# A change to a kernel

A Trainium2 kernel in raw Bass. Each change is traced through the code before it is run; then its result is given, and at the end why.

## The inputs

The reference program's inputs, by name, type and shape:

~~~text
L0_attn_x: float32 [4, 2048, 512]
L0_attn_ln_g: float32 [512]
L0_attn_ln_b: float32 [512]
L0_attn_W_qkv: float32 [512, 1536]
L0_attn_b_qkv: float32 [1536]
L0_attn_W_gate: float32 [512, 512]
L0_attn_b_gate: float32 [512]
L0_attn_W_proj: float32 [512, 512]
L0_attn_b_proj: float32 [512]
L0_ffn_U1: float32 [512, 128]
L0_ffn_V1: float32 [128, 2048]
L0_ffn_b1: float32 [2048]
L0_ffn_U2: float32 [2048, 128]
L0_ffn_V2: float32 [128, 512]
L0_ffn_b2: float32 [512]
~~~

## The kernel

This version passes the check below. Parts that the changes do not touch are left out, as marked.

~~~python
import concourse.bass as bass
from concourse import mybir
from contextlib import ExitStack
F32 = mybir.dt.float32
F32R = mybir.dt.float32r
ALU = mybir.AluOpType
ACT = mybir.ActivationFunctionType
AX = mybir.AxisListType
P = 128
BATCHES = 4
SEQ = 2048
DM = 512
HEAD = 32
DFF = 2048
RANK = 128
KT = DM // P
HPG = P // HEAD
FT = DFF // P
PAIRS = FT // 2
CHUNKS = BATCHES * SEQ // P
POSITIONS = SEQ // P
GROUP = 2 * P
GROUPS = CHUNKS // 2
EPS = 1e-5
NH = DM // HEAD
class Chunk:
    def __init__(self, p, off):
        self.p, self.off = p, off
        self.slot = off % 4
        self.half = off % 2
        m = 4 * p + off if isinstance(p, int) else None
        self.exists = m is None or 0 <= m < CHUNKS
        self.first = m is not None and m < BATCHES
        self.row = (p + off // 4) * P
    def done(self, per=1, i=1):
        return self.p * (4 * per) + (per * self.off + i)
    def dmas(self):
        return self.p * 16 + 16 * (self.off // 4 + 1)
class Group:
    def __init__(self, p, off):
        self.p, self.off = p, off
        g = 2 * p + off if isinstance(p, int) else None
        self.exists = g is None or 0 <= g < GROUPS
    def done(self, per=1, i=1):
        return self.p * (2 * per) + (per * self.off + i)
    def chunk(self, a):
        return Chunk(self.p, 2 * self.off + a)
def wait(eng, sem, value):
    if isinstance(value, int) and value <= 0:
        return
    eng.wait_ge(sem, value)
def is_last(p):
    return isinstance(p, int) and p == POSITIONS
def steps(eng, step):
    for p in (0, 1):
        for b in range(4):
            step(p, b)
    with eng.Fori(2, POSITIONS - 1) as p:
        for b in range(4):
            step(p, b)
    for p in (POSITIONS - 1, POSITIONS):
        for b in range(4):
            step(p, b)
def block_kernel(nc, x, ln_g, ln_b, w_qkv, b_qkv, w_gate, b_gate, w_proj, b_proj,
                 u1, v1, b1, u2, v2, b2, out, carry_dram):
    ctx = ExitStack()
    with ctx:
        def sb(name, shape, dt=F32):
            return ctx.enter_context(nc.sbuf_tensor(name, shape, dt))
        def sb_over(name, over, shape, dt):
            with nc.sbuf_tensor(name, shape, F32) as first:
                pass
            return first, sb(over, shape, dt)
        def sem(name):
            return ctx.enter_context(nc.semaphore(name))
# ... lines 76 to 81 left out
        GATE, KEY, QUERY, VALUE = range(4)
        bias = sb("bias", [P, 4, DM])
        bias_proj = sb("bias_proj", [P, DM])
        bias_out = sb("bias_out", [P, DM])
        cols = sb("cols", [P, FT + 2 * KT])
        b1_cols, g_cols, lnb_cols = cols[:, 0:FT], cols[:, FT:FT + KT], cols[:, FT + KT:FT + 2 * KT]
        causal_r = sb("causal", [P, P], F32R)
        causal = causal_r[:, :].bitcast(F32)
        ident = sb("ident", [P, P])
        minus_half, eps_col = sb("minus_half", [P, 1]), sb("eps_col", [P, 1])
        xs = sb("xs", [P, 4, DM])
        x1s = sb("x1s", [P, 4, DM])
        zs = sb("zs", [P, DM])
        gate = sb("gate", [P, DM])
        keys = sb("keys", [P, 2, DM])
        values = sb("values", [P, 2, DM])
        queries = sb("queries", [P, DM])
        query_t, key_hi = sb_over("query_t", "key_hi", [P, DM], F32R)
        query_t = query_t[:, :].rearrange("p (k n) -> p k n", k=KT)
        key_lo = sb("key_lo", [P, DM], F32R)
        key_sums = sb("key_sums", [P, DM])
        vector_rows = gate[0:FT + 2 * KT, 0:P]
        stats, moments = sb("stats", [P, 4, 6]), sb("moments", [P, 4, 2])
        small = sb("small", [P, 4, 6])
        stats1, moments1 = sb("stats1", [P, 6]), sb("moments1", [P, 2])
        small1 = sb("small1", [P, 2])
        gate_sum, gate_scale = sb("gate_sum", [P, 1]), sb("gate_scale", [P, 2])
        den = sb("den", [P, 3, NH])
        zt_hi, zt_lo = sb("zt_hi", [P, KT, P], F32R), sb("zt_lo", [P, KT, P], F32R)
        key_t_hi, key_t_lo = sb("key_t_hi", [P, KT, P], F32R), sb("key_t_lo", [P, KT, P], F32R)
        ot_hi, ot_lo = key_t_hi, key_t_lo
        query_bd_hi = sb("query_bd_hi", [P, KT, HPG, P], F32R)
        query_bd_lo = sb("query_bd_lo", [P, KT, HPG, P], F32R)
        state_bd = sb("state_bd", [P, 4, KT, P])
        probs = sb("probs", [P, 2, HPG * P])
        x1t_hi, x1t_lo = sb("x1t_hi", [P, KT, GROUP], F32R), sb("x1t_lo", [P, KT, GROUP], F32R)
        pt_hi, pt_lo = sb("pt_hi", [P, GROUP], F32R), sb("pt_lo", [P, GROUP], F32R)
        qt_hi, qt_lo = pt_hi, pt_lo
        h_hi = sb("h_hi", [P, 2, 2 * GROUP], F32R)
        h_full, h_lo = sb_over("h_full", "h_lo", [P, 2, 2 * GROUP], F32R)
        lnb_wide = probs[:, 0, :].rearrange("p (k n) -> p k n", k=KT)
        def bank(name):
            return ctx.enter_context(nc.psum_tensor(name, [P, DM], F32))
        ps_a = bank("ps_a")
        ps_b = bank("ps_b")
        ps_t = bank("ps_t")
        ps_c = bank("ps_c")
        ps_d = bank("ps_d")
        ps_h = [bank("ps_h0"), bank("ps_h1")]
        ps_q = bank("ps_q")
        names = """vectors_turned cols_ready stage_hi stage_lo stage_bias consts_pool state_zero query_zero
            biases late_biases vectors wide bias_ready
            x_stats x_small z_ready xb_ready tz_done zt_hi_ready zt_ready
            gate_done gate_evac gate_sig gate_scale_ready
            key_done key_steps key_ready key_hi_ready key_lo_ready
            query_done query_steps query_ready value_done value_ready
            sums_done den_steps tk_done key_t_hi_ready key_t_ready tq_done query_t_ready
            query_bd_hi_ready query_bd_ready
            scores_done probs_ready state_done state_ready ot_done ot_hi_ready ot_ready
            y_done x1_steps x1_small z1_ready x1b_ready tx_done x1t_hi_ready x1t_ready
            p_done pt_hi_ready pt_ready h_done h_full_ready h_hi_ready h_lo_ready
            qacc_done qt_hi_ready qt_ready result_done result_ready carry_in""".split()
        s = {n: sem(n) for n in names}
        x_in = [sem(f"x_in{i}") for i in range(4)]
        stored = [sem(f"stored{i}") for i in range(4)]
        carry_out = [sem(f"carry_out{i}") for i in range(4)]
        stage_in = [sem(f"stage_in{i}") for i in range(6)]
        wq_v = w_qkv.rearrange("(k p) n -> k p n", p=P)
        wg_v = w_gate.rearrange("(k p) n -> k p n", p=P)
        tiles = [(wg_v[k, :, :], wx_hi[:, k, GATE, :], wx_lo[:, k, GATE, :], None, None) for k in range(KT)]
        for group, third in ((KEY, 1), (QUERY, 0), (VALUE, 2)):
            tiles += [(wq_v[k, :, third * DM:(third + 1) * DM], wx_hi[:, k, group, :],
                       wx_lo[:, k, group, :], k, group) for k in range(KT)]
        wp_v = w_proj.rearrange("(k p) n -> k p n", p=P)
        tiles += [(wp_v[k, :, :], wp_hi[:, k, :], wp_lo[:, k, :], None, None) for k in range(KT)]
        flat = "p k n -> p (k n)"
        tiles.append((u1.rearrange("(k p) n -> p k n", p=P), u1_hi[:, :, :].rearrange(flat),
                      u1_lo[:, :, :].rearrange(flat), None, None))
        for i in range(FT // 4):
            four = slice(4 * i, 4 * i + 4)
            tiles.append((v1[:, i * DM:(i + 1) * DM], v1_hi[:, four, :].rearrange(flat),
                          v1_lo[:, four, :].rearrange(flat), None, None))
        for i in range(FT // 4):
            four = slice(4 * i, 4 * i + 4)
            tiles.append((u2[i * DM:(i + 1) * DM, :].rearrange("(k p) n -> p k n", p=P),
                          u2_hi[:, four, :].rearrange(flat), u2_lo[:, four, :].rearrange(flat), None, None))
        tiles.append((v2, v2_hi[:, :], v2_lo[:, :], None, None))
        FIRST = 4 * KT
        early_tiles = range(FIRST, FIRST + 3)
        late_tiles = [range(FIRST + 3, FIRST + 9), range(FIRST + 9, FIRST + 12), range(FIRST + 12, len(tiles))]
        def stage(t):
            i = t % 6
            return x1s[:, i, :] if i < 4 else h_full[:, i - 4, :]
        with_bias = [t for t, tile in enumerate(tiles) if tile[4] is not None]
        bias_order = [KEY, QUERY, VALUE]
        bias_banks = [ps_c, ps_d, ps_h[0]]
        block = ctx.enter_context(nc.Block())
        @block.sync
        def _(sp):
            def load_x(c):
                if not c.exists:
                    return
                wait(sp, s["x1_steps"], Chunk(c.p, c.off - 4).done(3, 1))
                sp.dma_start(xs[:, c.slot, :], x[c.slot, bass.ds(c.row, P), :]).then_inc(x_in[c.slot], 16)
            def store(c):
                sp.wait_ge(s["result_ready"], c.done())
                sp.dma_start(out[c.slot, bass.ds(c.row, P), :], x1s[:, c.slot, :]).then_inc(stored[c.slot], 16)
            at = 0
            for v, k in ((b1, FT), (ln_g, KT), (ln_b, KT)):
                sp.dma_start(vector_rows[at:at + k, :], v.rearrange("(k p) -> k p", p=P))\
                    .then_inc(s["vectors"], 16)
                at += k
            def load_tiles(ts):
                for t in ts:
                    src, slot = tiles[t][0], stage(t)
                    if t >= 6:
                        sp.wait_ge(s["stage_lo"], t - 5)
                        used = sum(w <= t - 6 for w in with_bias)
                        if used:
                            sp.wait_ge(s["stage_bias"], used)
                    dst = slot if len(src.shape) == 2 else slot.rearrange("p (k n) -> p k n", k=src.shape[1])
                    sp.dma_start(dst, src).then_inc(stage_in[t % 6], 16)
            load_x(Chunk(0, 0))
# ... lines 205 to 209 left out
            def step(p, b):
# ... lines 211 to 218 left out
                if c.exists:
                    sp.wait_ge(s["den_steps"], c.done(6, 2))
                    sp.dma_start(carry_dram[c.slot:c.slot + 1, :], key_sums[P - 1:P, :])\
                        .then_inc(carry_out[c.slot], 16)
                after = Chunk(p, b + 1)
                if after.exists and not after.first:
                    sp.wait_ge(carry_out[c.slot], c.dmas())
                    sp.dma_start(key_sums[:, :], carry_dram[after.slot:after.slot + 1, :].broadcast_to([P, DM]))\
                        .then_inc(s["carry_in"], 16)
                load_x(Chunk(p, b + 3))
# ... lines 229 to 233 left out
        def _(pool):
            E = nc.gpsimd
# ... lines 236 to 249 left out
            def tiny(out_, a, b, op, sem_):
                E.tensor_tensor(out_, a, b, op).then_inc(sem_, 1)
            def small_stats(c):
                if not c.exists:
                    return
                var, r, done = moments[:, c.slot, 1:2], small[:, c.slot, :], s["x_small"]
                pool.wait_ge(s["x_stats"], c.done(2, 2))
                wait(pool, s["value_ready"], Chunk(c.p, c.off - 4).done())
                tiny(r[:, 0:1], var, eps_col[:, :], ALU.add, done)
                pool.wait_ge(done, c.done(6, 1))
# ... lines 260 to 268 left out
            def add_bias(c):
                if c.exists:
                    pool.wait_ge(s["z_ready"], c.done())
                    E.tensor_tensor(xs[:, c.slot, :], xs[:, c.slot, :], bias_proj[:, :], ALU.add)\
                        .then_inc(s["xb_ready"], 1)
            pool.wait_ge(s["consts_pool"], 7)
# ... lines 275 to 278 left out
            def h_tail(g, i):
                pool.wait_ge(s["h_hi_ready"], g.done(PAIRS, i + 1))
                E.tensor_tensor(h_lo[:, i % 2, :], h_full[:, i % 2, :], h_hi[:, i % 2, :].bitcast(F32),
                                ALU.subtract).then_inc(s["h_lo_ready"], 1)
            def step(p, b):
# ... lines 284 to 286 left out
                if d.exists:
                    pool.wait_ge(s["z1_ready"], d.done())
                    E.tensor_tensor(x1s[:, d.slot, :], x1s[:, d.slot, :], bias_out[:, :], ALU.add)\
                        .then_inc(s["x1b_ready"], 1)
                if c.exists:
                    if c.first:
                        pool.wait_ge(s["query_zero"], 2)
                    if d.exists:
# ... lines 295 to 299 left out
                    for j in range(HPG):
                        rows = slice(HEAD * j, HEAD * (j + 1))
                        pool.wait_ge(s["query_bd_hi_ready"], c.done(HPG, j + 1))
                        if j:
                            pool.wait_ge(s["query_bd_ready"], c.done(HPG, j))
                        E.tensor_tensor(query_bd_lo[rows, :, j, :], query_t[rows, :, :],
                                        query_bd_hi[rows, :, j, :].bitcast(F32), ALU.subtract)\
                            .then_inc(s["query_bd_ready"], 1)
                    pool.wait_ge(s["query_bd_ready"], c.done(HPG, HPG))
                if ffn.exists and b % 2 == 0 and not is_last(p):
                    h_tail(ffn, pairs[0])
                if n.exists:
# ... lines 312 to 316 left out
                    E.tensor_tensor(queries[:, :], queries[:, :], eps_wide, ALU.add)\
                        .then_inc(s["query_ready"], 1)
                if ffn.exists and not is_last(p):
                    if b % 2:
                        h_tail(ffn, pairs[0])
                    h_tail(ffn, pairs[1])
                add_bias(Chunk(p, b + 1))
                if n.exists:
                    pool.wait_ge(s["key_hi_ready"], n.done())
                    E.tensor_tensor(key_lo[:, :], keys[:, n.half, :], key_hi[:, :].bitcast(F32),
                                    ALU.subtract).then_inc(s["key_lo_ready"], 1)
                if ffn.exists and not is_last(p):
                    h_tail(ffn, pairs[2])
                    h_tail(ffn, pairs[3])
# ... lines 331 to 339 left out
        def _(act):
            E = nc.scalar
            act.dma_start(bias[:, GATE, :], b_gate.rearrange("(a n) -> a n", a=1).broadcast_to([P, DM]))\
                .then_inc(s["biases"], 16)
            act.wait_ge(s["vectors_turned"], 1)
            E.activation(cols[:, :], ps_q[:, 0:FT + 2 * KT], ACT.Copy).then_inc(s["cols_ready"], 1)
            act.wait_ge(s["cols_ready"], 1)
            def z_head(c):
                if c.exists:
                    act.wait_ge(s["tz_done"], c.done())
                    E.activation(zt_hi[:, :, :].rearrange(flat), ps_t[:, :], ACT.Copy)\
                        .then_inc(s["zt_hi_ready"], 1)
            def tile_heads(ts):
                for t in ts:
                    _, hi, _, k, _ = tiles[t]
                    act.wait_ge(stage_in[t % 6], 16 * (t // 6 + 1))
                    scale = 1.0 if k is None else g_cols[:, k:k + 1]
                    E.activation(hi, stage(t), ACT.Copy, scale=scale).then_inc(s["stage_hi"], 1)
# ... lines 358 to 361 left out
            for group, third in ((KEY, 1), (QUERY, 0), (VALUE, 2)):
                act.dma_start(bias[:, group, :], b_row[:, third * DM:(third + 1) * DM].broadcast_to([P, DM]))\
                    .then_inc(s["biases"], 16)
            tile_heads(range(6, FIRST))
            act.dma_start(bias_proj[:, :], b_proj.rearrange("(a n) -> a n", a=1).broadcast_to([P, DM]))\
                .then_inc(s["late_biases"], 16)
            act.dma_start(bias_out[:, :], b2.rearrange("(a n) -> a n", a=1).broadcast_to([P, DM]))\
                .then_inc(s["late_biases"], 16)
            def gelu(g, i):
                act.wait_ge(s["h_done"], g.done(PAIRS, i + 1))
                for a in range(2):
                    last = E.activation(h_full[:, i % 2, a * GROUP:(a + 1) * GROUP],
                                        ps_h[i % 2][:, a * GROUP:(a + 1) * GROUP], ACT.Gelu_apprx_tanh,
                                        bias=b1_cols[:, 2 * i + a:2 * i + a + 1])
                last.then_inc(s["h_full_ready"], 1)
            def step(p, b):
                n, c, d = Chunk(p, b), Chunk(p, b - 1), Chunk(p, b - 2)
                ffn = Group(p, (b - 3) // 2) if b % 2 else Group(p, (b - 4) // 2)
                pairs = range(4) if b % 2 else range(4, 8)
                if c.exists:
                    act.wait_ge(s["tq_done"], c.done())
                    E.activation(query_t.rearrange(flat), ps_t[:, :], ACT.Copy)\
                        .then_inc(s["query_t_ready"], 1)
                if n.exists:
                    act.wait_ge(s["gate_evac"], n.done())
                    E.activation(gate[:, :], gate[:, :], ACT.Sigmoid, accum_out=gate_sum[:, :])\
                        .then_inc(s["gate_sig"], 1)
                if isinstance(p, int) and 4 * p + b == 0:
                    tile_heads(early_tiles)
                if d.exists:
                    act.wait_ge(s["tx_done"], d.done())
                    E.activation(x1t_hi[:, :, d.half * P:(d.half + 1) * P],
                                 ps_t[:, :].rearrange("p (k n) -> p k n", k=KT), ACT.Copy)\
                        .then_inc(s["x1t_hi_ready"], 1)
                if c.exists:
                    if c.first:
                        act.wait_ge(s["query_zero"], 2)
                    act.wait_ge(s["query_t_ready"], c.done())
                    for j in range(HPG):
                        rows = slice(HEAD * j, HEAD * (j + 1))
                        E.activation(query_bd_hi[rows, :, j, :], query_t[rows, :, :], ACT.Copy)\
                            .then_inc(s["query_bd_hi_ready"], 1)
                if c.exists:
                    act.wait_ge(s["tk_done"], c.done())
                    E.activation(key_t_hi[:, :, :].rearrange(flat), ps_t[:, :], ACT.Copy)\
                        .then_inc(s["key_t_hi_ready"], 1)
                if b % 2 and ffn.exists:
                    act.wait_ge(s["p_done"], ffn.done())
                    E.activation(pt_hi[:, :], ps_c[:, 0:GROUP], ACT.Copy).then_inc(s["pt_hi_ready"], 1)
                if ffn.exists and b % 2 == 0:
                    gelu(ffn, pairs[0])
                if ffn.exists and b % 2:
                    gelu(ffn, pairs[0])
                if ffn.exists:
                    gelu(ffn, pairs[1])
                if n.exists:
                    act.wait_ge(s["key_ready"], n.done())
                    if c.exists:
                        act.wait_ge(s["scores_done"], c.done(KT, 2))
                        act.wait_ge(s["query_bd_ready"], c.done(HPG, HPG))
                    E.activation(key_hi[:, :], keys[:, n.half, :], ACT.Copy).then_inc(s["key_hi_ready"], 1)
                if ffn.exists:
                    gelu(ffn, pairs[2])
                if c.exists:
                    act.wait_ge(s["ot_done"], c.done())
                    E.activation(ot_hi[:, :, :].rearrange(flat), ps_b[:, :], ACT.Copy)\
                        .then_inc(s["ot_hi_ready"], 1)
                z_head(Chunk(p, b + 1))
                if ffn.exists:
                    gelu(ffn, pairs[3])
                    if b % 2 == 0:
                        act.wait_ge(s["qacc_done"], ffn.done())
                        E.activation(qt_hi[:, :], ps_q[:, 0:GROUP], ACT.Copy).then_inc(s["qt_hi_ready"], 1)
                if isinstance(p, int) and 4 * p + b < 3:
                    tile_heads(late_tiles[b])
            steps(act, step)
        @block.vector
        def _(dve):
            E = nc.vector
            def x_stats_wait(c):
                if c.exists:
                    dve.wait_ge(x_in[c.slot], c.dmas())
                    wait(dve, s["x_small"], Chunk(c.p, c.off - 4).done(6, 6))
            def x_stats(c):
                if c.exists:
                    E.bn_stats(stats[:, c.slot, :], xs[:, c.slot, :]).then_inc(s["x_stats"], 1)
            def x_moments(c):
                if c.exists:
                    E.bn_aggr(moments[:, c.slot, :], stats[:, c.slot, :]).then_inc(s["x_stats"], 1)
            def x_norm(c):
                if c.exists:
                    dve.wait_ge(s["x_small"], c.done(6, 2))
                    before = Chunk(c.p, c.off - 3)
                    if before.exists:
                        dve.wait_ge(s["tx_done"], before.done())
                    E.tensor_scalar(zs[:, :], xs[:, c.slot, :], moments[:, c.slot, 0:1], small[:, c.slot, 1:2],
                                    ALU.subtract, ALU.mult).then_inc(s["z_ready"], 1)
            for half in (query_bd_hi, query_bd_lo):
                E.memset(half[:, :, :, :].rearrange("p k j n -> p (k j n)").bitcast(F32), 0.0)\
                    .then_inc(s["query_zero"], 1)
            E.memset(state_bd[:, :, :, :].rearrange("p b k n -> p (b k n)"), 0.0).then_inc(s["state_zero"], 1)
            def first_stats(m):
                x_stats_wait(Chunk(0, m))
                x_stats(Chunk(0, m))
                dve.wait_ge(s["x_stats"], 2 * m + 1)
                x_moments(Chunk(0, m))
            first_stats(0)
            x_norm(Chunk(0, 0))
            dve.wait_ge(s["cols_ready"], 1)
            def z_tail(c):
                if c.exists:
                    dve.wait_ge(s["zt_hi_ready"], c.done())
                    E.tensor_tensor(zt_lo[:, :, :].rearrange(flat), ps_t[:, :],
                                    zt_hi[:, :, :].rearrange(flat).bitcast(F32), ALU.subtract)\
                        .then_inc(s["zt_ready"], 1)
            def tile_tails(ts):
                for t in ts:
                    _, hi, lo, k, _ = tiles[t]
                    dve.wait_ge(s["stage_hi"], t + 1)
                    if k is None:
                        E.tensor_tensor(lo, stage(t), hi.bitcast(F32), ALU.subtract)\
                            .then_inc(s["stage_lo"], 1)
                    else:
                        E.scalar_tensor_tensor(out=lo, in0=stage(t), scalar=g_cols[:, k:k + 1],
                                               in1=hi.bitcast(F32), op0=ALU.mult, op1=ALU.subtract)\
                            .then_inc(s["stage_lo"], 1)
# ... lines 488 to 499 left out
            def squared_relu(n, done, chain, ps, group, dst, between=lambda: None):
                dve.wait_ge(done, n.done())
                E.scalar_tensor_tensor(out=dst, in0=ps[:, :], scalar=small[:, n.slot, 4:5],
                                       in1=bias[:, group, :], op0=ALU.mult, op1=ALU.add).then_inc(chain, 1)
                dve.wait_ge(chain, n.done(3, 1))
                E.scalar_tensor_tensor(out=dst, in0=dst, scalar=gate_scale[:, 1:2], in1=gate[:, :],
                                       op0=ALU.mult, op1=ALU.mult).then_inc(chain, 1)
                between()
                dve.wait_ge(chain, n.done(3, 2))
                E.scalar_tensor_tensor(out=dst, in0=dst, scalar=0.0, in1=dst, op0=ALU.max, op1=ALU.mult)\
                    .then_inc(chain, 1)
            def h_head(g, i, tail=False):
                dve.wait_ge(s["h_full_ready"], g.done(PAIRS, i + 1))
                E.tensor_copy(h_hi[:, i % 2, :], h_full[:, i % 2, :]).then_inc(s["h_hi_ready"], 1)
                if tail:
                    dve.wait_ge(s["h_hi_ready"], g.done(PAIRS, i + 1))
                    dve.wait_ge(s["h_lo_ready"], g.done(PAIRS, i))
                    E.tensor_tensor(h_lo[:, i % 2, :], h_full[:, i % 2, :], h_hi[:, i % 2, :].bitcast(F32),
                                    ALU.subtract).then_inc(s["h_lo_ready"], 1)
            def step(p, b):
# ... lines 520 to 523 left out
                def x1t_tail():
                    if d.exists:
                        dve.wait_ge(s["x1t_hi_ready"], d.done())
                        part = slice(d.half * P, (d.half + 1) * P)
                        E.tensor_tensor(x1t_lo[:, :, part], ps_t[:, :].rearrange("p (k n) -> p k n", k=KT),
                                        x1t_hi[:, :, part].bitcast(F32), ALU.subtract).then_inc(s["x1t_ready"], 1)
                if n.exists:
                    dve.wait_ge(s["gate_done"], n.done())
                    E.tensor_tensor(gate[:, :], ps_b[:, :], bias[:, GATE, :], ALU.add)\
                        .then_inc(s["gate_evac"], 1)
                    dve.wait_ge(s["gate_sig"], n.done())
# ... lines 535 to 546 left out
                if b % 2:
                    g = Group(p, (b - 5) // 2)
                    for a in range(2):
                        if g.exists:
# ... lines 551 to 553 left out
                            dve.wait_ge(s["x1b_ready"], r.done())
                            E.tensor_tensor(x1s[:, r.slot, :], ps[:, :], x1s[:, r.slot, :], ALU.add)\
                                .then_inc(s["result_ready"], 1)
                if n.exists:
                    if c.exists:
                        dve.wait_ge(s["tq_done"], c.done())
                    squared_relu(n, s["query_done"], s["query_steps"], ps_b, QUERY, queries[:, :])
                x_norm(Chunk(p, b + 1))
                if c.exists:
# ... lines 563 to 572 left out
                if n.exists:
                    dve.wait_ge(s["value_done"], n.done())
                    E.scalar_tensor_tensor(out=values[:, n.half, :], in0=ps_a[:, :],
                                           scalar=small[:, n.slot, 4:5], in1=bias[:, VALUE, :],
                                           op0=ALU.mult, op1=ALU.add).then_inc(s["value_ready"], 1)
                if ffn.exists and b % 2:
# ... lines 579 to 581 left out
                if c.exists:
                    for ft in range(KT):
                        ps = (ps_c, ps_d)[ft % 2]
                        dve.wait_ge(s["scores_done"], c.done(KT, ft + 1))
                        E.tensor_tensor(probs[:, ft % 2, :].rearrange("p (j t) -> p j t", j=HPG),
                                        ps[:, :].rearrange("p (j t) -> p j t", j=HPG),
                                        causal.unsqueeze(1).broadcast_to([P, HPG, P]), ALU.mult)\
                            .then_inc(s["probs_ready"], 1)
                        if ft == 1 and ffn.exists:
                            h_head(ffn, pairs[2], finishing)
                    dve.wait_ge(s["state_done"], c.done())
                    for j in range(HPG):
                        q = slice(HEAD * j, HEAD * (j + 1))
                        mine = state_bd[q, c.slot, :, q]
                        new = ps_c[:, :].rearrange("p (k n) -> p k n", k=KT)[q, :, q]
                        last = E.tensor_tensor(mine, new, mine, ALU.add)
                    last.then_inc(s["state_ready"], 1)
                    dve.wait_ge(s["ot_hi_ready"], c.done())
                    E.tensor_tensor(ot_lo[:, :, :].rearrange(flat), ps_b[:, :],
                                    ot_hi[:, :, :].rearrange(flat).bitcast(F32), ALU.subtract)\
                        .then_inc(s["ot_ready"], 1)
                elif ffn.exists:
                    h_head(ffn, pairs[2], finishing)
# ... lines 605 to 607 left out
                if n.exists:
                    den_steps = s["den_steps"]
                    dve.wait_ge(s["sums_done"], n.done())
                    if c.exists:
                        dve.wait_ge(carry_out[c.slot], c.dmas())
                    if n.first:
                        E.tensor_copy(key_sums[:, :], ps_b[:, :]).then_inc(den_steps, 1)
                    else:
                        dve.wait_ge(s["carry_in"], Chunk(n.p, n.off - 4).done(16, 16))
                        E.tensor_tensor(key_sums[:, :], ps_b[:, :], key_sums[:, :], ALU.add).then_inc(den_steps, 1)
                    dve.wait_ge(den_steps, n.done(6, 1))
                    dve.wait_ge(s["query_ready"], n.done())
# ... lines 620 to 631 left out
                if c.exists:
                    dve.wait_ge(s["y_done"], c.done())
                    dve.wait_ge(s["xb_ready"], c.done())
                    before = Chunk(c.p, c.off - 4)
                    if before.exists:
                        dve.wait_ge(stored[c.slot], before.dmas())
                    E.tensor_tensor(x1s[:, c.slot, :], ps_a[:, :], xs[:, c.slot, :], ALU.add)\
                        .then_inc(s["x1_steps"], 1)
                    dve.wait_ge(s["x1_steps"], c.done(3, 1))
                    E.bn_stats(stats1[:, :], x1s[:, c.slot, :]).then_inc(s["x1_steps"], 1)
                    dve.wait_ge(s["x1_steps"], c.done(3, 2))
                    wait(dve, s["x1_small"], d.done(2, 2))
# ... lines 644 to 650 left out
                if c.exists:
# ... lines 652 to 655 left out
                    elif d.exists:
                        dve.wait_ge(s["tx_done"], d.done())
                    E.tensor_scalar(zs[:, :], x1s[:, c.slot, :], moments1[:, 0:1], small1[:, 1:2],
                                    ALU.subtract, ALU.mult).then_inc(s["z1_ready"], 1)
                x_moments(ahead)
# ... lines 661 to 668 left out
        def _(pe):
            E = nc.tensor
            def product(ps, weights, moving, start=True, stop=True):
                last = len(weights) - 1
                for i, ((wh, wl), (mh, ml)) in enumerate(zip(weights, moving)):
                    E.matmul(ps, wh, mh, start=start and i == 0, stop=False)
                    E.matmul(ps, wh, ml, start=False, stop=False)
                    mm = E.matmul(ps, wl, mh, start=False, stop=stop and i == last)
                return mm
            def transpose4(src, done):
                for k in range(KT):
                    mm = E.transpose(ps_t[:, k * P:(k + 1) * P], src[:, k * P:(k + 1) * P], ident[:, :])
                mm.then_inc(done, 1)
            def project(group, ps, done):
                product(ps[:, :], [(zt_hi[:, k, :], zt_lo[:, k, :]) for k in range(KT)],
                        [(wx_hi[:, k, group, :], wx_lo[:, k, group, :]) for k in range(KT)]).then_inc(done, 1)
# ... lines 685 to 688 left out
            def bias_products(i):
                if i == 0:
                    pe.wait_ge(s["wide"], KT)
                for t in with_bias[KT * i:KT * (i + 1)]:
                    k = tiles[t][3]
                    pe.wait_ge(stage_in[t % 6], 16 * (t // 6 + 1))
                    E.matmul(bias_banks[i][:, :], lnb_wide[:, k, :], stage(t), start=k == 0, stop=k == KT - 1)\
                        .then_inc(s["stage_bias"], 1)
            def tz(c):
                if not c.exists:
                    return
                pe.wait_ge(s["z_ready"], c.done())
                before = Chunk(c.p, c.off - 2)
                if before.exists:
                    pe.wait_ge(s["key_t_ready"], before.done())
                transpose4(zs, s["tz_done"])
            tz(Chunk(0, 0))
            def h_pair(g, i):
                if i == 0:
                    pe.wait_ge(s["pt_ready"], g.done())
                if i >= 2:
                    pe.wait_ge(s["h_full_ready"], g.done(PAIRS, i - 1))
                else:
                    wait(pe, s["h_full_ready"], Group(g.p, g.off - 1).done(PAIRS, PAIRS - 1 + i))
                for a in range(2):
                    j = 2 * i + a
                    mm = product(ps_h[i % 2][:, a * GROUP:(a + 1) * GROUP], [(v1_hi[:, j, :], v1_lo[:, j, :])],
                                 [(pt_hi[:, :], pt_lo[:, :])])
                mm.then_inc(s["h_done"], 1)
            def q_pair(g, i):
                pe.wait_ge(s["h_lo_ready"], g.done(PAIRS, i + 1))
                if i == 0:
                    wait(pe, s["qt_ready"], Group(g.p, g.off - 1).done())
                cols = [slice(a * GROUP, (a + 1) * GROUP) for a in range(2)]
                mm = product(ps_q[:, 0:GROUP], [(u2_hi[:, 2 * i + a, :], u2_lo[:, 2 * i + a, :]) for a in range(2)],
                             [(h_hi[:, i % 2, q], h_lo[:, i % 2, q]) for q in cols],
                             start=i == 0, stop=i == PAIRS - 1)
                if i == PAIRS - 1:
                    mm.then_inc(s["qacc_done"], 1)
            def step(p, b):
                n, c, d = Chunk(p, b), Chunk(p, b - 1), Chunk(p, b - 2)
# ... lines 730 to 732 left out
                if n.exists:
# ... lines 734 to 736 left out
                    else:
                        bias_products(0)
                        bias_products(1)
                        pe.wait_ge(s["stage_lo"], KT)
                    project(GATE, ps_b, s["gate_done"])
                    if not c.exists:
                        bias_products(2)
                        pe.wait_ge(s["stage_lo"], 2 * KT)
# ... lines 745 to 751 left out
                if n.exists:
                    if d.exists:
                        pe.wait_ge(s["x1_steps"], d.done(3, 1))
                    project(KEY, ps_a, s["key_done"])
                    if not c.exists:
                        pe.wait_ge(s["stage_lo"], FIRST)
                if d.exists:
                    pe.wait_ge(s["z1_ready"], d.done())
                    if c.exists:
                        pe.wait_ge(s["query_t_ready"], c.done())
                    else:
                        pe.wait_ge(s["key_t_ready"], d.done())
                    transpose4(zs, s["tx_done"])
                if result is not None and result.exists:
                    pe.wait_ge(s["qt_ready"], result.done())
                    for a in range(2):
                        cols = slice(a * P, (a + 1) * P)
                        ps = (ps_c, ps_d)[a]
                        before = d if d.exists else Chunk(0, CHUNKS - 1)
                        if a:
                            pe.wait_ge(s["probs_ready"], before.done(KT, KT))
                        else:
                            pe.wait_ge(s["state_ready"], before.done())
                        product(ps[:, :], [(qt_hi[:, cols], qt_lo[:, cols])], [(v2_hi[:, :], v2_lo[:, :])])\
                            .then_inc(s["result_done"], 1)
                if n.exists:
                    pe.wait_ge(s["gate_evac"], n.done())
                    project(QUERY, ps_b, s["query_done"])
                if c.exists:
                    if d.exists:
                        pe.wait_ge(s["x1t_ready"], d.done())
                    else:
                        pe.wait_ge(s["query_t_ready"], c.done())
                    pe.wait_ge(s["key_ready"], c.done())
                    transpose4(keys[:, c.half, :], s["tk_done"])
                if b % 2 and ffn.exists:
                    if isinstance(p, int) and p == 0:
                        pe.wait_ge(s["stage_lo"], len(tiles))
                    pe.wait_ge(s["x1t_ready"], d.done())
                    pe.wait_ge(s["state_ready"], d.done())
                    if result.exists:
                        pe.wait_ge(s["result_ready"], result.chunk(0).done())
                    product(ps_c[:, 0:GROUP], [(u1_hi[:, k, :], u1_lo[:, k, :]) for k in range(KT)],
                            [(x1t_hi[:, k, :], x1t_lo[:, k, :]) for k in range(KT)]).then_inc(s["p_done"], 1)
                if ffn.exists and b % 2 == 0:
                    h_pair(ffn, pairs[0])
                if n.exists:
                    pe.wait_ge(s["key_steps"], n.done(3, 1))
                    project(VALUE, ps_a, s["value_done"])
                if ffn.exists and b % 2:
                    h_pair(ffn, pairs[0])
                if ffn.exists:
                    h_pair(ffn, pairs[1])
                if c.exists:
                    if n.exists:
                        pe.wait_ge(s["query_steps"], n.done(3, 1))
                    else:
                        pe.wait_ge(s["den_steps"], c.done(6, 1))
                    if not c.first:
                        pe.wait_ge(s["state_ready"], Chunk(c.p, c.off - 4).done())
                    def earlier(fts):
                        if not c.first:
                            for ft in fts:
                                E.matmul(ps_b[:, ft * P:(ft + 1) * P], state_bd[:, c.slot, ft, :],
                                         query_t[:, ft, :], start=ft == 0, stop=False, skip_group_check=True)
                    def scores(ft):
                        ps = (ps_c, ps_d)[ft % 2]
                        if ft >= 2:
                            pe.wait_ge(s["probs_ready"], c.done(KT, ft - 1))
                        else:
                            if result is not None and result.exists:
                                pe.wait_ge(s["result_ready"], result.chunk(ft).done())
                            if b % 2 and ffn.exists and ft == 0:
                                pe.wait_ge(s["pt_ready"], ffn.done())
                            if d.exists:
                                if ft == 0:
                                    pe.wait_ge(s["state_ready"], d.done())
                                else:
                                    pe.wait_ge(s["probs_ready"], d.done(KT, KT))
                        product(ps[:, :], [(key_t_hi[:, ft, :], key_t_lo[:, ft, :])],
                                [(query_bd_hi[:, ft, :, :].rearrange("p j t -> p (j t)"),
                                  query_bd_lo[:, ft, :, :].rearrange("p j t -> p (j t)"))])\
                            .then_inc(s["scores_done"], 1)
                    def mix(ft):
                        pe.wait_ge(s["probs_ready"], c.done(KT, ft + 1))
                        for j in range(HPG):
                            h = ft * HPG + j
                            mm = E.matmul(ps_b[HEAD * j:HEAD * (j + 1), ft * P:(ft + 1) * P],
                                          values[:, c.half, h * HEAD:(h + 1) * HEAD],
                                          probs[:, ft % 2, j * P:(j + 1) * P],
                                          start=c.first and ft == 0, stop=True,
                                          tile_position=(0, HEAD * j), skip_group_check=True)
                        return mm
                    earlier((0, 1))
                    pe.wait_ge(s["query_bd_ready"], c.done(HPG, HPG))
                    pe.wait_ge(s["key_t_ready"], c.done())
                    scores(0)
                    earlier((2, 3))
                    scores(1)
                    pe.wait_ge(s["value_ready"], c.done())
                    mix(0)
                if ffn.exists:
                    q_pair(ffn, pairs[0])
                    h_pair(ffn, pairs[2])
                if c.exists:
                    scores(2)
                    mix(1)
                if ffn.exists:
                    q_pair(ffn, pairs[1])
                if c.exists:
                    scores(3)
                    mix(2)
                    pe.wait_ge(s["probs_ready"], c.done(KT, 3))
                    for ft in range(KT):
                        cols = slice(ft * P, (ft + 1) * P)
                        mm = E.matmul(ps_c[:, cols], keys[:, c.half, cols], values[:, c.half, cols],
                                      start=True, stop=True)
                    mm.then_inc(s["state_done"], 1)
                    mix(3).then_inc(s["ot_done"], 1)
                tz(Chunk(p, b + 1))
                if ffn.exists:
                    h_pair(ffn, pairs[3])
                    q_pair(ffn, pairs[2])
                if n.exists:
                    if c.exists:
                        pe.wait_ge(s["ot_ready"], c.done())
                    pe.wait_ge(s["key_lo_ready"], n.done())
                    E.matmul(ps_b[:, :], causal_r[:, :], key_hi[:, :], start=True, stop=False)
                    E.matmul(ps_b[:, :], causal_r[:, :], key_lo[:, :], start=False, stop=True)\
                        .then_inc(s["sums_done"], 1)
                if c.exists:
                    if c.first:
                        pe.wait_ge(s["stage_lo"], FIRST + KT)
                    pe.wait_ge(s["ot_ready"], c.done())
                    if n.exists:
                        pe.wait_ge(s["value_ready"], n.done())
                    elif d.exists:
                        pe.wait_ge(s["x1_steps"], d.done(3, 1))
                    product(ps_a[:, :], [(ot_hi[:, k, :], ot_lo[:, k, :]) for k in range(KT)],
                            [(wp_hi[:, k, :], wp_lo[:, k, :]) for k in range(KT)]).then_inc(s["y_done"], 1)
                if ffn.exists:
                    q_pair(ffn, pairs[3])
            steps(pe, step)
_INS = ['L0_attn_x', 'L0_attn_ln_g', 'L0_attn_ln_b', 'L0_attn_W_qkv', 'L0_attn_b_qkv', 'L0_attn_W_gate',
        'L0_attn_b_gate', 'L0_attn_W_proj', 'L0_attn_b_proj', 'L0_ffn_U1', 'L0_ffn_V1', 'L0_ffn_b1',
        'L0_ffn_U2', 'L0_ffn_V2', 'L0_ffn_b2']
def kernel(**inputs):
    import numpy as _np
    import concourse.bacc as _bacc
    from concourse import mybir as _mybir
    from concourse.bass_utils import run_bass_kernel_spmd as _run
    nc = _bacc.Bacc("TRN2", target_bir_lowering=False, num_devices=1, dynamic_dma_scratch_size=64)
    arrays, args = {}, []
    for name in _INS:
        a = _np.ascontiguousarray(inputs[name])
        arrays[name] = a
        args.append(nc.dram_tensor(name, a.shape, _mybir.dt.from_np(a.dtype), kind="ExternalInput").ap())
    out = nc.dram_tensor("out", (BATCHES, SEQ, DM), _mybir.dt.float32, kind="ExternalOutput").ap()
    carry_dram = nc.dram_tensor("carry_rows", (BATCHES, DM), _mybir.dt.float32, kind="Internal").ap()
    block_kernel(nc, *args, out, carry_dram)
    r = _run(nc, [arrays], core_ids=[0])
    return r.results[0]["out"]
~~~

## The check

Each version is built for the chip and then run in the instruction-level simulator with its race detector on. The run must end, and the outputs must be finite and agree with the reference within bounds. A version can fail by a data race, a semaphore race, a deadlock, NaN or inf, wrong values, a read of memory that it has not written, or a refusal by the build. The simulator fills memory that was never written with NaN and refuses most reads of bytes that still belong to an earlier tile.

## Change 1, to the kernel above

~~~diff
--- before.py
+++ after.py
@@ -137,7 +137,7 @@
             query_done query_steps query_ready value_done value_ready
             sums_done den_steps tk_done key_t_hi_ready key_t_ready tq_done query_t_ready
             query_bd_hi_ready query_bd_ready
-            scores_done probs_ready state_done state_ready ot_done ot_hi_ready ot_ready
+            scores_done earlier_done probs_ready state_done state_ready ot_done ot_hi_ready ot_ready
             y_done x1_steps x1_small z1_ready x1b_ready tx_done x1t_hi_ready x1t_ready
             p_done pt_hi_ready pt_ready h_done h_full_ready h_hi_ready h_lo_ready
             qacc_done qt_hi_ready qt_ready result_done result_ready carry_in""".split()
@@ -417,7 +417,8 @@
                 if n.exists:
                     act.wait_ge(s["key_ready"], n.done())
                     if c.exists:
-                        act.wait_ge(s["scores_done"], c.done(KT, 2))
+                        if not c.first:
+                            act.wait_ge(s["earlier_done"], Chunk(c.p, c.off - 4).done())
                         act.wait_ge(s["query_bd_ready"], c.done(HPG, HPG))
                     E.activation(key_hi[:, :], keys[:, n.half, :], ACT.Copy).then_inc(s["key_hi_ready"], 1)
                 if ffn.exists:
@@ -812,8 +813,11 @@
                     def earlier(fts):
                         if not c.first:
                             for ft in fts:
-                                E.matmul(ps_b[:, ft * P:(ft + 1) * P], state_bd[:, c.slot, ft, :],
-                                         query_t[:, ft, :], start=ft == 0, stop=False, skip_group_check=True)
+                                mm = E.matmul(ps_b[:, ft * P:(ft + 1) * P], state_bd[:, c.slot, ft, :],
+                                              query_t[:, ft, :], start=ft == 0, stop=False,
+                                              skip_group_check=True)
+                                if ft == KT - 1:
+                                    mm.then_inc(s["earlier_done"], 1)
                     def scores(ft):
                         ps = (ps_c, ps_d)[ft % 2]
                         if ft >= 2:
@@ -842,31 +846,30 @@
                                           start=c.first and ft == 0, stop=True,
                                           tile_position=(0, HEAD * j), skip_group_check=True)
                         return mm
-                    earlier((0, 1))
                     pe.wait_ge(s["query_bd_ready"], c.done(HPG, HPG))
                     pe.wait_ge(s["key_t_ready"], c.done())
                     scores(0)
-                    earlier((2, 3))
                     scores(1)
+                    earlier(range(KT))
                     pe.wait_ge(s["value_ready"], c.done())
                     mix(0)
+                    mix(1)
                 if ffn.exists:
                     q_pair(ffn, pairs[0])
                     h_pair(ffn, pairs[2])
                 if c.exists:
                     scores(2)
-                    mix(1)
+                    scores(3)
                 if ffn.exists:
                     q_pair(ffn, pairs[1])
                 if c.exists:
-                    scores(3)
-                    mix(2)
                     pe.wait_ge(s["probs_ready"], c.done(KT, 3))
                     for ft in range(KT):
                         cols = slice(ft * P, (ft + 1) * P)
                         mm = E.matmul(ps_c[:, cols], keys[:, c.half, cols], values[:, c.half, cols],
                                       start=True, stop=True)
                     mm.then_inc(s["state_done"], 1)
+                    mix(2)
                     mix(3).then_inc(s["ot_done"], 1)
                 tz(Chunk(p, b + 1))
                 if ffn.exists:
~~~

### Trace

1. The hunks, in order.
   - Names: adds semaphore `earlier_done`.
   - ACT: before `key_hi`, the wait `scores_done >= c.done(KT, 2)` goes. In its place, for non-first `c`, comes `earlier_done >= Chunk(c.p, c.off - 4).done()`. The `query_bd_ready` wait stays.
   - PE `earlier`: the ft = 3 matmul increments `earlier_done`. Touches `ps_b`, `state_bd`, `query_t`.
   - PE order: was e(0,1), s0, e(2,3), s1, mix0, q/h pairs, s2, mix1, q pair, s3, mix2, state, mix3. Now s0, s1, e(0..3), mix0, mix1, q/h pairs, s2, s3, q pair, state, mix2, mix3. Touches `ps_b`, `ps_c`, `ps_d`, both `probs` slots, `scores_done`, `state_done`.

2. New semaphore. The name list reaches 73 entries, and 18 more come from `x_in`, `stored`, `carry_out` and `stage_in`, so 91 in all. The Trainium skill's overview gives 256 per NeuronCore. It is created through `s` before its use.

3. Counts of `earlier_done`. Only chunks with m >= 4 increment, once each, at ft = KT - 1 = 3.
   - m = 4 (p=1, off=0): count 1. ACT sees it as `c` at p=1, b=1 and waits 1*4 + (0-4+1) = 1.
   - m = 7 is `c` at p=2, b=0 as off = -1. The loop starts at p=2 with a register, so m is None and `first` is False. The wait is 4*2 + (-5+1) = 4, and the count after m=7 is 4.
   - p=5, b=2: `c` is m=21, wait 20-2 = 18, count 21-3 = 18.
   - Last wait: n = 63, c = 62 at p=15, b=3, off 2: 60-1 = 59 = 62-3. For c = 63 there is no n, so the increment to 60 has no waiter.
   - First chunks m = 0..3 skip both sides; m=3 appears at p=1, b=0 with off -1 and integer m = 3, so `first` is True.
   The counts match, and all increments come from PE in program order, so no other increment can satisfy a wait.

4. Does the `key_hi` write still wait for every reader of the bytes below? `sb_over("query_t", "key_hi", ...)` frees `query_t` and allocates `key_hi` at its place, so the two share memory. Readers of `query_t` for `c` in the printed code:
   - PE `earlier`, all four ft. The increment is on ft = 3, the last one. The tensor-engine page states that MATMULs complete in program order, so ft 0..2 are finished as well.
   - ACT `query_bd_hi`: Pool's `query_bd_lo` waits for `query_bd_hi_ready`, and ACT waits for `query_bd_ready >= c.done(HPG, HPG)`.
   - Pool `query_bd_lo`, covered by that same wait.
   For a first chunk, `earlier` issues nothing, so PE has no read of `query_t`. The scores read `query_bd_*` and `key_t_*`, not `query_t`. The removed wait therefore leaves no reader uncovered.

5. Did later ACT writes lean on `scores_done(c, 2)`? `ot_hi` overwrites `key_t_hi`, which all four scores read. It waits for `ot_done`, on mix(3), issued after scores(3). Gelu pair 2 waits for `h_done`, set by `h_pair(pairs[2])` after scores(1). The next `query_bd_hi` comes after `tq_done` and `query_t_ready` of the next step, later in PE order than scores(3). `zt_hi` waits for `tz_done`. Each has its own later PE signal.

6. `probs` slots. DVE writes `probs[:, ft % 2]` after `scores_done >= c.done(KT, ft+1)`.
   - ft=2 overwrites slot 0, read by mix(0); scores(2) is issued after mix(0).
   - ft=3 overwrites slot 1, read by mix(1); scores(3) now follows scores(2), but mix(1) was moved ahead of both, so it is complete when `scores_done` reaches 4.
   - Next chunk, ft=0 and ft=1: mix(2) and mix(3) precede scores(0) and scores(1) of that chunk.
   Had mix(1) come behind scores(3), slot 1 would be exposed; its move ahead of both closes that.

7. `ps_c` and `ps_d`. scores(2) into `ps_c` waits for `probs_ready` 1, scores(3) into `ps_d` for 2. The state matmuls write `ps_c` after `probs_ready` 3, so DVE's ft=2 read is over. DVE's ft=3 read is of `ps_d`, another bank. State then stays in `ps_c` while mix(2) and mix(3) write `ps_b`; DVE reads `ps_c` after `state_done`. The next `ps_c` writer waits for `state_ready` (scores(0), the p product or the result).

8. `ps_b` and its written bits. `earlier` now runs in one piece with start on ft=0. That clears the bank's bits on all four quadrants; ft 1..3 find clear bits and overwrite, as the PSUM page describes. Then mix 0..3 add with start False. Is there any `ps_b` write between? scores use `ps_c`/`ps_d`, `q_pair` uses `ps_q`, `h_pair` uses `ps_h`: none. For first chunks mix(0) starts each of the four quadrants once, and later mixes overwrite other columns. The entry wait on `query_steps(n, 1)` (or `den_steps`) still precedes `earlier`, so the DVE evacuation of `ps_b` is done. No ACT or DVE read of `ps_b` occurs before `ot_done`.

9. Can the new PE order deadlock? mix(1) now waits for `probs_ready` 2 before `q_pair(pairs[0])` and `h_pair(pairs[2])`. DVE's ft=1 needs only scores(1), already issued. Its increment comes before `h_head(ffn, pairs[2])`, which needs `h_pair(pairs[2])` and gelu. So PE passes mix(1), issues the pair, ACT runs gelu, DVE proceeds to ft=2. ACT reaches gelu 2 only after `key_hi`; that needs `earlier_done`, issued before mix(0). scores(3) waits for 2, already met. Then `q_pair(pairs[1])` needs Pool's `h_tail(pairs[1])`, which precedes Pool's `key_hi_ready` wait. The `probs_ready` 3 wait needs DVE past `h_head(pairs[2])`, fed by gelu 2, whose matmuls are issued. mix(3) needs ft=3, fed by scores(3).
   DVE reaches `state_done` after ft=3, and PE issues state without needing mix(2) or mix(3). In the last trip, p=16 b=0, n is absent: ACT skips the `key_hi` block, and a DVE tail for pair 2 waits on an earlier `h_lo_ready` count. Lines 563-572 and 579-581 of DVE are left out, but they precede ft=0, which mix(0) already required before the pairs.

10. `h_full`/`h_lo` share bytes as well. The relative order of q0, h2, q1, h3, q2 is unchanged, so gelu 2 still follows q0 and gelu 3 follows q1.

11. State data. `earlier` reads `state_bd[:, c.slot]` after `state_ready` of c-4. DVE rewrites that slot only after `state_done`, later in PE order. The `keys` and `values` operands stay in the `c.half` slots, and their ready waits still precede the state matmuls.

12. Weighing: no fault followed from any step. The riskiest new access is ACT's early `key_hi` write over `query_t`. The increment on the ft = 3 matmul, with counts m - 3 on both sides, closes it, together with `query_bd_ready`. The second, DVE's ft = 3 write into `probs` slot 1, is closed by mix(1) standing before scores(3). The forecast is a pass; the residue lies in the omitted lines.

Verdict before the run: it passes the check (chance of passing: 92 in 100).

### Result

The version passed the check.

## Why change 1 passed

A near version read memory that it had not written, or went out of bounds:

~~~text
RuntimeError: Attempt to read data for sbuf tensor query_t (id: 33) accessed memory that's potentially conflicting with
  - key_hi (line 69, 
~~~

From that version to this one:

~~~diff
--- before.py
+++ after.py
@@ -138,5 +138,5 @@
             sums_done den_steps tk_done key_t_hi_ready key_t_ready tq_done query_t_ready
             query_bd_hi_ready query_bd_ready
-            scores_done probs_ready state_done state_ready ot_done ot_hi_ready ot_ready
+            scores_done earlier_done probs_ready state_done state_ready ot_done ot_hi_ready ot_ready
             y_done x1_steps x1_small z1_ready x1b_ready tx_done x1t_hi_ready x1t_ready
             p_done pt_hi_ready pt_ready h_done h_full_ready h_hi_ready h_lo_ready
@@ -418,5 +418,6 @@
                     act.wait_ge(s["key_ready"], n.done())
                     if c.exists:
-                        act.wait_ge(s["scores_done"], c.done(KT, 2))
+                        if not c.first:
+                            act.wait_ge(s["earlier_done"], Chunk(c.p, c.off - 4).done())
                         act.wait_ge(s["query_bd_ready"], c.done(HPG, HPG))
                     E.activation(key_hi[:, :], keys[:, n.half, :], ACT.Copy).then_inc(s["key_hi_ready"], 1)
@@ -813,6 +814,9 @@
                         if not c.first:
                             for ft in fts:
-                                E.matmul(ps_b[:, ft * P:(ft + 1) * P], state_bd[:, c.slot, ft, :],
-                                         query_t[:, ft, :], start=ft == 0, stop=False, skip_group_check=True)
+                                mm = E.matmul(ps_b[:, ft * P:(ft + 1) * P], state_bd[:, c.slot, ft, :],
+                                              query_t[:, ft, :], start=ft == 0, stop=False,
+                                              skip_group_check=True)
+                                if ft == KT - 1:
+                                    mm.then_inc(s["earlier_done"], 1)
                     def scores(ft):
                         ps = (ps_c, ps_d)[ft % 2]
~~~

`key_hi` is placed over `query_t` by `sb_over`, so ACT's `key_hi` write must follow PE's last read of `query_t`, which is made in `earlier`. The original kernel issued `earlier((2, 3))` before `scores(1)`. MATMULs complete in program order (the Trainium skill's TensorE page), so `scores_done >= c.done(KT, 2)` also covered those reads.

The near version has the same new PE order, with `earlier(range(KT))` after `scores(1)`, but keeps the old ACT wait. That wait can pass once `scores(1)` completes, with up to four `query_t` reads outstanding. Its `query_bd_ready` wait covers only the ACT and Pool readers. The message names `query_t` as read and `key_hi` as the conflicting tensor. The reader is likely the matmul in `earlier`, though the message prints no instruction.

The passing version increments `earlier_done` on the ft = 3 matmul, and ACT waits for it. For m >= 4 both sides count m - 3: 1 at m = 4, 4 at m = 7, 59 at m = 62. Chunks 0 to 3 issue no `earlier`, so they need no such wait. The deciding rule is from the code: the overlay needs a signal that follows its last reader. How either version behaves on a chip is not run.

The trace in hindsight. The forecast was right. Step 4 decided it: it found the overlay, listed the printed readers of `query_t` and closed the PE ones with the ft = 3 increment; step 3 matched the counts.

Step 2 is false: "The name list reaches 73 entries" should be 72, and "so 91 in all" should be 90 with the 18 others. The 90 are still below the 256 on the core, of which some are reserved.

Step 5's remark on the next `query_bd_hi` rests partly on left-out lines, since the transpose that increments `tq_done` is not printed. Step 9 depends in part on the left-out DVE lines before ft = 0. The pass settles the deadlock doubt for the simulated run only.

To carry over. When matmuls are moved past the one whose semaphore releases an overlaid buffer, check that the overwriting engine's wait still follows the last moved read. If a new semaphore replaces that wait, count its increments and waits on the skipped first chunks too.
